# A change to a kernel

A Trainium2 kernel in raw Bass. Each change is traced through the code before it is run; then its result is given, and at the end why.

## The inputs

From the reference program:

~~~python
kernel_name = 'mk_sandwich_d2_jaxref_r8_2873a3'
~~~

The reference program's inputs, by name, type and shape:

~~~text
L0_attn_X: float32 [8, 256, 128]
L0_attn_Wq: float32 [128, 1024]
L0_attn_Wk: float32 [128, 256]
L0_attn_Wv: float32 [128, 256]
L0_attn_Wpost: float32 [1024, 128]
L0_ffn_router_w: float32 [128, 16]
L0_ffn_router_b: float32 [16]
L0_ffn_w1: float32 [16, 128, 256]
L0_ffn_b1: float32 [16, 256]
L0_ffn_w2: float32 [16, 256, 128]
L0_ffn_b2: float32 [16, 128]
L1_attn_ln_w: float32 [4, 128]
L1_attn_ln_b: float32 [4, 128]
L1_attn_in_w: float32 [4, 128, 644]
L1_attn_conv_w: float32 [4, 4, 384]
L1_attn_conv_b: float32 [4, 384]
L1_attn_dt_bias: float32 [4, 4]
L1_attn_A_log: float32 [4, 4]
L1_attn_Dp: float32 [4, 4]
L1_attn_norm_w: float32 [4, 256]
L1_attn_out_w: float32 [4, 256, 128]
L1_ffn_g1: float32 [128]
L1_ffn_be1: float32 [128]
L1_ffn_mix_w: float32 [128, 128]
L1_ffn_mix_b: float32 [128]
L1_ffn_g2: float32 [128]
L1_ffn_be2: float32 [128]
L1_ffn_router_w: float32 [128, 8]
L1_ffn_w1: float32 [8, 128, 512]
L1_ffn_b1: float32 [8, 512]
L1_ffn_w2: float32 [8, 512, 128]
L1_ffn_b2: float32 [8, 128]
~~~

## The kernel

This version passes the check below. Parts that the changes do not touch are left out, as marked.

~~~python
from contextlib import ExitStack
import concourse.bass as bass
from concourse import mybir
F32 = mybir.dt.float32
F32R = mybir.dt.float32r
ALU = mybir.AluOpType
ACT = mybir.ActivationFunctionType
AX = mybir.AxisListType
P = 128
EPS = 1e-5
def wait(eng, sem, value):
    if isinstance(value, int) and value <= 0:
        return
    eng.wait_ge(sem, value)
def rolled(eng, times, body):
    body(0)
    if times > 1:
        with eng.Fori(1, times) as i:
            body(i)
def chain(eng, sem, start=0):
    count = [start]
    def link(ins):
        count[0] += 1
        ins.then_inc(sem, 1)
        eng.wait_ge(sem, count[0])
    link.count = count
    return link
class Memory:
# ... lines 29 to 37 left out
    def sb(self, name, shape, dt=F32):
        return self.tensors.enter_context(self.nc.sbuf_tensor(name, shape, dt))
    def sem(self, name):
        if self.sems is None:
            return self.ctx.enter_context(self.nc.semaphore(name))
        self.sems.append(self.nc.alloc_semaphore(name=name))
        return self.sems[-1]
def layer_norm_stats(v, mem, name, src, ready=lambda t: None):
    bn, merged = mem.sem(name + "_bn"), mem.sem(name + "_merged")
    for half in range(2):
        tiles = range(8 * half, 8 * half + 8)
        for t in tiles:
            ready(t)
            v.bn_stats(mem.stats[:, t, :], src(t)).then_inc(bn, 1)
        v.wait_ge(bn, 8 * half + 8)
        for t in tiles:
            v.bn_aggr(mem.mv[:, t, :], mem.stats[:, t, :]).then_inc(merged, 1)
        v.wait_ge(merged, 8 * half + 8)
        v.tensor_scalar(mem.var[:, 8 * half:8 * half + 8], mem.mv[:, 8 * half:8 * half + 8, 1], EPS, None,
                        ALU.add).then_inc(mem.var_ready, 1)
def layer_norm_power(g, mem, rstd_ready):
    for half in range(2):
        cols = slice(8 * half, 8 * half + 8)
        g.wait_ge(mem.var_ready, half + 1)
        g.tensor_tensor(mem.rstd[:, cols], mem.var[:, cols], mem.neg_half[:, cols], ALU.pow).then_inc(rstd_ready, 1)
def attention(nc, mem, x_all, w):
    NB, TPB = 8, 2
    NT = NB * TPB
    G, W, E = 4, 4, 64
# ... lines 67 to 131 stand in the diff
    O = ps[:, 6, 0:256].rearrange("p (w e) -> p w e", w=W)
# ... lines 133 to 138 stand in the diff
    names = "qk_mm q_sb k_sb s_mm max_ready p_ready t_mm pT_act pT_dve o_mm r_ready a_ready aT_mm aT_sb"
    s = {n: mem.sem("a1_" + n) for n in names.split()}
    with nc.Block() as block:
        def steps(eng, emit, lag):
            def body(b):
                for j in range(STEPS):
                    def back(l, j=j):
                        if j >= l:
                            return b * STEPS + (j - l), j - l, b
                        if isinstance(b, int) and b == 0:
                            return None
                        return b * STEPS + (j - l), j - l + STEPS, b - 1
                    emit(back, (b, j))
# ... lines 152 to 158 left out
                        return None
                    return NB * STEPS + j - l, STEPS + j - l, NB - 1
                emit(back, None)
        @block.tensor
# ... lines 163 to 170 stand in the diff
                if st == 0:
                    last = pe.matmul(Kp, w["Wkk"][:, g, :, :].rearrange("p r e -> p (r e)"),
                                     nT[:, bass.ds(b * 256, 256)], start=True, stop=True)
                last.then_inc(s["qk_mm"], 1)
            def emit(back, here):
                now = back(0)
                if now:
                    k, j, b = now
                    if j + 1 < STEPS:
# ... lines 180 to 192 stand in the diff
                    pe.wait_ge(s["pT_act"], k2 + 1)
                    pe.wait_ge(s["pT_dve"], k2 + 1)
                    wait(pe, s["aT_sb"], k2)
                    for h in range(W):
                        for tt in range(TPB):
                            last = pe.matmul(O[:, h, :], pT[:, j2 % 2, tt, h, :],
                                             V[:, b2 * TPB + tt, j2 // 2, :], start=(tt == 0), stop=(tt == 1))
# ... lines 200 to 218 left out
        def _(a):
            def emit(back, here):
# ... lines 221 to 230 left out
                if back(1):
# ... lines 232 to 234 left out
                    a.copy(pT[:, j1 % 2, 0, :, :], T[:, 0, :, :]).then_inc(s["pT_act"], 1)
            steps(a, emit, 1)
        @block.vector
        def _(v):
            def copies(k, j, b):
# ... lines 240 to 248 stand in the diff
                    v.wait_ge(s["s_mm"], k + 1)
                    wait(v, s["p_ready"], k - 1)
                    v.tensor_reduce(nm[:, j % 2, :], S[:, j % 2, :, :], AX.X, ALU.max,
# ... lines 252 to 256 left out
                if back(2):
# ... lines 258 to 264 left out
                    v.tensor_tensor(At[:, j2 % 2, :].rearrange("p (w e) -> p w e", w=W), O,
                                    rden[:].rearrange("p (w o) -> p w o", o=1).broadcast_to([P, W, E]),
                                    ALU.mult).then_inc(s["a_ready"], 1)
# ... lines 268 to 272 left out
                if back(2):
                    v.wait_ge(s["aT_mm"], k2 + 1)
                    g, st = j2 // 2, j2 % 2
                    v.tensor_copy(AT[:, 2 * g:2 * g + 2, bass.ds(b2 * 256 + st * P, P)], ATp).then_inc(s["aT_sb"], 1)
            copies(0, 0, 0)
            steps(v, emit, 2)
    CH = NT // 4
    PTs = mem.stage_c
    r_all = mem.tokens_a
    n = {k: mem.sem("a2_" + k) for k in "p_mm p_sb pt_mm n_sb r_sb".split()}
# ... lines 283 to 320 stand in the diff
    mem.var_ready = mem.sem(name + "_var")
    def add(eng, q):
        eng.wait_ge(norm_step, 4 * q + 4)
        part = slice(4 * q, 4 * q + 4)
        return eng.tensor_tensor(x_all[:, part, :], x_all[:, part, :], r_all[:, part, :], ALU.add).then_inc(x_step, 1)
    with nc.Block() as block:
        @block.vector
        def _(v):
            layer_norm_stats(v, mem, name, lambda t: r_all[:, t, :])
            for t in range(16):
                v.wait_ge(rstd_ready, t // 8 + 1)
                v.tensor_scalar(r_all[:, t, :], r_all[:, t, :], mem.mv[:, t, 0:1], mem.rstd[:, t:t + 1],
                                ALU.subtract, ALU.mult).then_inc(norm_step, 1)
            for q in (2, 3):
                add(v, q)
            v.wait_ge(x_step, 4)
        @block.gpsimd
        def _(g):
            layer_norm_power(g, mem, rstd_ready)
            for q in (0, 1):
# ... lines 341 to 355 stand in the diff
        @block.vector
        def _(v):
            layer_norm_stats(v, mem, name, lambda t: x_all[:, t, :])
            def low(g):
                v.wait_ge(nT_sb, g + 1)
                v.wait_ge(high_sb, g + 1)
                v.tensor_tensor(parts[1][:, group(g)], nT[:, group(g)], parts[0][:, group(g)].bitcast(F32),
                                ALU.subtract).then_inc(low_sb, 1)
            for g in range(GROUPS):
                v.wait_ge(rstd_ready, g // 2 + 1)
                wait(v, nT_mm, g - 1)
                for u in range(4):
                    t = 4 * g + u
                    v.tensor_scalar(ntile[:, g % 2, u, :], x_all[:, t, :], mem.mv[:, t, 0:1], mem.rstd[:, t:t + 1],
                                    ALU.subtract, ALU.mult).then_inc(n_ready, 1)
                if parts and g:
                    low(g - 1)
            if parts:
                low(GROUPS - 1)
                v.wait_ge(low_sb, GROUPS)
            if add_to is not None:
                for g in range(GROUPS):
                    v.wait_ge(l_mm, g + 1)
                    tiles = add_to[:, 4 * g:4 * g + 4, :].rearrange("p t d -> p (t d)")
                    v.tensor_tensor(tiles, tiles, results[:, group(g)], ALU.add).then_inc(sum_sb, 1)
                v.wait_ge(sum_sb, GROUPS)
        @block.gpsimd
        def _(g):
            layer_norm_power(g, mem, rstd_ready)
        @block.tensor
        def _(pe):
# ... lines 387 to 395 stand in the diff
            for g in range(GROUPS):
                pe.wait_ge(n_ready, 4 * g + 4)
                wait(pe, nT_sb, g - 1)
                if parts:
                    wait(pe, high_sb, g - 1)
                for u in range(4):
                    last = pe.transpose(ps[:, g % 2, u * P:(u + 1) * P], ntile[:, g % 2, u, :], ident[:])
                last.then_inc(nT_mm, 1)
                if g:
                    product(g - 1)
            product(GROUPS - 1)
        @block.scalar
        def _(a):
            def copied(dst, g, done):
                if pre is None:
# ... lines 411 to 421 stand in the diff
    N = NT * experts
    def tile3(x):
        return x[:, 0:N].rearrange("p (t e) -> p t e", e=experts)
    def over_experts(x):
        return x.rearrange("p (t o) -> p t o", o=1).broadcast_to([P, NT, experts])
    L, above, equal, seen, gates = (tile3(x) for x in (mem.r_logits, mem.r_above, mem.r_equal, mem.r_seen, mem.gates))
    best = mem.best
    small = mem.r_small
    centred, exp_ready, gates_ready = (mem.sem(name + "_" + s) for s in ("centred", "exp_ready", "gates_ready"))
    cT_mm, cT_sb, b_mm, acc_ready = (mem.sem(name + "_" + s) for s in ("cT_mm", "cT_sb", "b_mm", "acc_ready"))
    best_ready = mem.sem(name + "_best")
    cT = mem.gatesT
    with nc.Block() as block:
        @block.vector
        def _(v):
            link = chain(v, mem.sem(name + "_route_step"))
# ... lines 438 to 443 left out
            for t in range(NT):
                v.max(best[:, t, :], L[:, t, :]).then_inc(best_ready, 1)
            v.wait_ge(best_ready, NT)
# ... lines 447 to 458 left out
            v.wait_ge(exp_ready, 1)
# ... lines 460 to 463 left out
            v.tensor_tensor(gates, gates, over_experts(small[:, 3, :]), ALU.mult).then_inc(gates_ready, 1)
        @block.scalar
        def _(a):
            a.wait_ge(centred, 1)
            a.activation(mem.r_exp[:, 0:N], mem.r_exp[:, 0:N], ACT.Exp).then_inc(exp_ready, 1)
            for q in range(4):
                a.wait_ge(cT_mm, q + 1)
                a.copy(cT[0:experts, q * 512:(q + 1) * 512], ps[0:experts, 3 + q % 2, :]).then_inc(cT_sb, 1)
            for q in range(4):
                a.wait_ge(b_mm, q + 1)
                a.copy(acc[:, 4 * q:4 * q + 4, :].rearrange("p t d -> p (t d)"), ps[:, 5 + q % 2, :]).then_inc(acc_ready, 1)
        @block.tensor
        def _(pe):
            pe.wait_ge(gates_ready, 1)
            for q in range(4):
                wait(pe, cT_sb, q - 1)
                for u in range(4):
                    last = pe.transpose(ps[0:experts, 3 + q % 2, u * P:(u + 1) * P], gates[:, 4 * q + u, :], ident[:])
                last.then_inc(cT_mm, 1)
            for q in range(4):
                pe.wait_ge(cT_sb, q + 1)
                wait(pe, acc_ready, q - 1)
                for u in range(4):
                    t = 4 * q + u
# ... lines 488 to 494 stand in the diff
    ps = mem.ps
    W1, W2, Hs = mem.W1, mem.W2, mem.hidden
    H = ps[:, 0:4, :].rearrange("p (s h) t -> p s h t", s=2)
    Y = ps[:, 4:6, :]
    w_in = [mem.sem(f"{name}_w_in{u}") for u in range(2)]
    h_mm, h_sb, y_mm, acc_done = (mem.sem(name + "_" + s) for s in ("h_mm", "h_sb", "y_mm", "acc_done"))
    w_split = mem.sem(name + "_w_split")
    bias, bias_ready = mem.bias, mem.sem(name + "_bias_ready")
    with nc.Block() as block:
        def steps(eng, emit):
            def body(i):
                for u in range(2):
                    for c in range(CH):
                        k = i * (2 * CH) + (u * CH + c)
                        if u == 0 and c == 0:
                            back = None if isinstance(i, int) and i == 0 else (k - 1, i - 1, 1, CH - 1)
                        else:
                            back = (k - 1, i, u if c else u - 1, c - 1 if c else CH - 1)
                        emit((k, i, u, c), back)
# ... lines 514 to 519 left out
        def _(sp):
            def body(i):
                for u in range(2):
                    wait(sp, y_mm, (i - 1) * (2 * CH) + (u + 1) * CH)
                    sp.dma_start(W1[:, u, :], w1[i, u, :, :] if isinstance(i, int) else w1[bass.ds(i, 1), u, :, :].rearrange("a p f -> p (a f)")).then_inc(w_in[u], 16)
                    w2v = w2[i, u, :, :].rearrange("(h p) d -> p h d", p=P) if isinstance(i, int) else \
                        w2[bass.ds(i, 1), u, :, :].rearrange("a (h p) d -> p (a h) d", p=P)
                    sp.dma_start(W2[:, u, :, :], w2v).then_inc(w_in[u], 16)
            rolled(sp, ROUNDS, body)
# ... lines 529 to 553 left out
        def _(a):
            def emit(now, back):
                if now:
                    k, i, u, c = now
                    a.wait_ge(h_mm, k + 1)
                    wait(a, y_mm, k - 1)
                    a.wait_ge(bias_ready, i * 2 + (u + 1))
                    for h in range(HALF):
                        last = a.activation(Hs[:, c % 2, h, :], H[:, c % 2, h, :], func,
                                            bias=bias[:, u, h:h + 1])
                    last.then_inc(h_sb, 1)
            steps(a, emit)
        @block.vector
        def _(v):
            def split(i, u):
# ... lines 569 to 571 left out
                v.tensor_tensor(W1l[:, u, :], W1[:, u, :], W1h[:, u, :].bitcast(F32), ALU.subtract).then_inc(w_split, 1)
            def copy_bias(i, u):
                v.tensor_copy(bias[:, u, :], b1T[:, bass.ds(i * 4 + u * 2, 2)]).then_inc(bias_ready, 1)
            def emit(now, back):
                if back:
# ... lines 577 to 579 left out
                    for t in range(4):
                        tok = 4 * c + t
                        last = v.scalar_tensor_tensor(out=acc[:, tok, :], in0=Y[:, c % 2, t * P:(t + 1) * P],
                                                      scalar=gate_of(tok, i, u), in1=acc[:, tok, :],
                                                      op0=ALU.mult, op1=ALU.add)
                    last.then_inc(acc_done, 1)
                    if c == 0 and not (isinstance(i, int) and i == ROUNDS - 1 and u == 1):
# ... lines 587 to 592 stand in the diff
            steps(v, emit)
def add_tokens(nc, mem, name, tokens, more):
    done = mem.sem(name + "_done")
    with nc.Block() as block:
        @block.vector
        def _(v):
            for q in range(4):
                part = slice(4 * q, 4 * q + 4)
                v.tensor_tensor(tokens[:, part, :], tokens[:, part, :], more[:, part, :], ALU.add).then_inc(done, 1)
            v.wait_ge(done, 4)
LOG1P = (0.9999999954, -0.4999990399, 0.3333000404, -0.2495455887, 0.1967811726, -0.153118631,
         0.1061426468, -0.05706420072, 0.0199071609, -0.003256378468)
C_DTB, C_A, C_DP, C_CW, C_CB, C_LNW, C_LNB = 0, 4, 8, 12, 24, 27, 28
C_ALL = 32
class Steps:
    def __init__(self, eng, sem, per):
        self.eng, self.sem, self.per = eng, sem, per
    def at(self, turn):
        self.turn, self.j = turn, 0
    def link(self, ins):
        self.mark(ins)
        self.join()
    def mark(self, ins):
        self.j += 1
        assert self.j <= self.per
        ins.then_inc(self.sem, 1)
    def join(self):
# ... lines 620 to 644 stand in the diff
                g.memset(m[:], 1.0).then_inc(mask_step, 1)
            g.memset(mem.eps4[:], 4 * EPS).then_inc(mask_step, 1)
            g.wait_ge(mask_step, 3)
            g.affine_select(out=mem.upto[:], in_=mem.upto[:], pattern=[[1, P]], compare_op=ALU.is_ge, fill=0.0,
                            base=0, channel_multiplier=-1).then_inc(masks, 1)
# ... lines 650 to 672 stand in the diff
    ps, ident = mem.ps, mem.ident
    xnp, dtp = ps[:, 0, :], ps[:, 0, 0:4 * Q]
    Xp = [ps[:, 1, :], ps[:, 2, :], ps[:, 1, :]]
# ... lines 676 to 681 left out
    tab, in_all, out_all = mem.layers, mem.in_all, mem.out_all
# ... lines 683 to 692 left out
    def schedule(eng, norm, front, tile, late):
# ... lines 694 to 698 left out
        def body(i):
# ... lines 700 to 731 left out
    with nc.Block() as block:
        @block.tensor
        def _(pe):
# ... lines 735 to 766 left out
            def tile(back):
# ... lines 768 to 786 left out
                if back(0):
                    k, q, u, M, i = back(0)
                    tok = slice(q * P, (q + 1) * P)
# ... lines 790 to 800 left out
                if back(0):
                    k, q, u, M, i = back(0)
                    tok = slice(q * P, (q + 1) * P)
# ... lines 804 to 898 left out
        def _(v):
# ... lines 900 to 918 left out
                    v.tensor_scalar(m.veps[:], m.mv[:, :, 1], EPS, None, ALU.add).then_inc(s["var_ready"], 1)
# ... lines 920 to 926 left out
            def front(M, i, u, piece):
                lc = m.lc[:, u, :]
                l = i // 2
                def conv(c):
                    v.wait_ge(s["x_sb"], M * 3 + (c + 1))
                    xc = m.xc[:, c, :].rearrange("p (b t) -> p b t", b=2)
                    for tap in range(3):
                        ins = v.scalar_tensor_tensor(out=xc, in0=mem.xp[:, c, :, tap:tap + 256],
# ... lines 935 to 1013 left out
            def late(back):
                if back(2):
# ... lines 1016 to 1018 left out
                    tok = (i % 2) * 8 + (u * 4 + q)
# ... lines 1020 to 1024 left out
        def _(g):
# ... lines 1026 to 1035 left out
                    g.tensor_tensor(m.rstd[:], m.veps[:], mem.neg_half[:, 0:Q], ALU.pow).then_inc(s["rstd_ready"], 1)
# ... lines 1037 to 1039 left out
            def tile(back):
                if back(1):
# ... lines 1042 to 1044 left out
                    g.tensor_tensor(m.y2[:, q % 2, :], m.y1[:, q % 2, :], m.g[:, u, q, :], ALU.mult).then_inc(s["y2_ready"], 1)
                if back(0):
# ... lines 1047 to 1051 left out
                    g.tensor_tensor(heads(m.dtx[:, q % 2, :]), heads(m.xB[:, q % 2, 0:256]), over(m.sp[:, u, q, :], 64),
                                    ALU.mult).then_inc(s["dtx_ready"], 1)
                    if q % 2 == 0:
# ... lines 1055 to 1057 left out
                        g.tensor_tensor(heads(m.dtxw[:]), heads(m.dtx[:, q % 2, :]), over(m.ec[:, q % 2, 4:8], 64),
                                        ALU.mult).then_inc(s["dtxw_ready"], 1)
# ... lines 1060 to 1066 left out
                if back(0):
# ... lines 1068 to 1070 left out
                    g.tensor_tensor(heads(m.y0[:, q % 2, :]), heads(m.xB[:, q % 2, 0:256]),
                                    over(m.Dp[:, u, :], 64), ALU.mult).then_inc(s["y0_ready"], 1)
            schedule(g, norm, front, tile, lambda back: None)
def normalise(nc, mem, name, src, dst):
    rstd_ready, done = mem.sem(name + "_rstd"), mem.sem(name + "_done")
    mem.var_ready = mem.sem(name + "_var")
    with nc.Block() as block:
        @block.vector
        def _(v):
            layer_norm_stats(v, mem, name, lambda t: src[:, t, :])
            for t in range(16):
                v.wait_ge(rstd_ready, t // 8 + 1)
                v.tensor_scalar(dst[:, t, :], src[:, t, :], mem.mv[:, t, 0:1], mem.rstd[:, t:t + 1],
                                ALU.subtract, ALU.mult).then_inc(done, 1)
            v.wait_ge(done, 16)
        @block.gpsimd
        def _(g):
            layer_norm_power(g, mem, rstd_ready)
# ... lines 1089 to 1091 left out
    mem.hidden = mem.sb(name + "_hidden", [P, 2, 2, 512])
    mem.W1h, mem.W1l = mem.sb(name + "_W1h", [P, 2, 256], F32R), mem.sb(name + "_W1l", [P, 2, 256], F32R)
    return mem.sb(name + "_high", [P, 2048], F32R), mem.sb(name + "_low", [P, 2048], F32R)
def program(nc, t, out):
    with ExitStack() as ctx:
        mem = Memory(nc, ctx)
        NT = 16
        x_all = mem.sb("x_all", [P, NT, P])
        mem.ps = ctx.enter_context(nc.psum_tensor("ps", [P, 8, 512], F32))
        mem.big_a = mem.sb("big_a", [P, 2048])
        mem.tokens_b = mem.sb("tokens_b", [P, NT, P])
        mem.tokens_a = mem.sb("tokens_a", [P, NT, P])
        mem.ident = mem.sb("ident", [P, P])
# ... lines 1105 to 1111 stand in the diff
        mem.best, mem.r_small, mem.gatesT = mem.sb("best", [P, NT, 8]), mem.sb("r_small", [P, 4, NT]), mem.sb("gatesT", [16, NT * P])
        mem.keep = {e: mem.sb(f"keep{e}", [P, NT * e]) for e in (16, 8)}
        mem.layers, mem.layer_rows = mem.sb("layers", [P, 4, C_ALL]), mem.sb("layer_rows", [P, 3, 4, 4])
        mem.in_all, mem.out_all = mem.sb("in_all", [P, 4, 644]), mem.sb("out_all", [P, 8, P])
        mem.upto, mem.after, mem.eps4 = mem.sb("upto", [P, P]), mem.sb("after", [P, P]), mem.sb("eps4", [P, 1])
        mem.xp = mem.sb("xp", [P, 3, 2, 259])
        mem.W1, mem.W2 = mem.sb("W1", [P, 2, 256]), mem.sb("W2", [P, 2, 2, P])
        mem.bias = mem.sb("bias", [P, 2, 2])
        w["router0"], w["router1"] = mem.sb("router0", [P, 16]), mem.sb("router1", [P, 8])
        w["mix_w"], w["mix_b"], w["ones"] = mem.sb("mix_w", [P, P]), mem.sb("mix_b", [1, P]), mem.sb("ones", [1, P])
        w["rb0"] = mem.sb("rb0", [P, 16])
# ... lines 1123 to 1129 stand in the diff
        ident_zero = mem.sem("ident_zero")
        out_done = mem.sem("out_done")
        mem.phase()
        w["Wq"] = mem.sb("Wq", [P, 1024])
# ... lines 1134 to 1141 stand in the diff
        mem.big_b, mem.big_c = mem.sb("big_b", [P, 8 * 2048]), mem.sb("big_c", [P, 4096])
        vector_rows, at = [], {}
        place = [0, 0]
        def vector(name, tile, src):
# ... lines 1146 to 1154 left out
        vector("conv_b", 1, t["L1_attn_conv_b"].rearrange("l (c p) -> (l c) p", p=P))
        vector("ln_w", 1, t["L1_attn_ln_w"])
        vector("ln_b", 1, t["L1_attn_ln_b"])
        vector("norm_w", 1, t["L1_attn_norm_w"].rearrange("l (c p) -> (l c) p", p=P))
        b1_at = [0, 32]
        vec_in_n = 16 * (len(vector_rows) + 7)
        with nc.Block() as block:
            @block.sync
            def _(sp):
                sp.dma_start(x_all[:], t["L0_attn_X"].rearrange("b (t p) d -> p (b t) d", p=P)).then_inc(mem.x_in, 16)
                sp.dma_start(w["Wv"][:], t["L0_attn_Wv"]).then_inc(w["attn_in"], 16)
                wk = t["L0_attn_Wk"].rearrange("d (g e) -> d g e", g=4)
                for r in range(2):
                    sp.dma_start(w["Wkk"][:, :, r, :], wk).then_inc(w["attn_in"], 16)
                sp.dma_start(w["Wq"][:], t["L0_attn_Wq"]).then_inc(w["attn_in"], 16)
                sp.dma_start(w["Wpost"][:], t["L0_attn_Wpost"].rearrange("(c p) d -> p c d", p=P)).then_inc(w["attn_in"], 16)
                sp.wait_ge(rows_zero, 2)
                for tile, at, src in vector_rows:
                    n = src.shape[0]
                    sp.dma_start(rows[tile][at:at + n, :], src).then_inc(mem.vec_in, 16)
                sp.dma_start(w["router0"][:], t["L0_ffn_router_w"]).then_inc(mem.vec_in, 16)
                sp.dma_start(w["router1"][:], t["L1_ffn_router_w"]).then_inc(mem.vec_in, 16)
                sp.dma_start(w["rb0"][:], t["L0_ffn_router_b"].rearrange("(o e) -> o e", o=1).broadcast_to([P, 16])).then_inc(mem.vec_in, 16)
                sp.dma_start(w["b2_0"][:], t["L0_ffn_b2"]).then_inc(mem.vec_in, 16)
# ... lines 1179 to 1195 stand in the diff
                    v.memset(rows[i][:], 0.0).then_inc(rows_zero, 1)
                v.memset(w["ones"][:], 1.0)
                for e in (16, 8):
                    v.memset(mem.keep[e][:], 1.0).then_inc(keep_zero, 1)
                v.wait_ge(keep_zero, 2)
                for e in (16, 8):
                    v.memset(mem.keep[e][:].rearrange("p (t e) -> p t e", e=e)[:, :, 0:1], 0.0).then_inc(keep_zero, 1)
                v.wait_ge(keep_zero, 4)
            @block.gpsimd
            def _(g):
                g.memset(mem.neg_half[:], -0.5)
                g.memset(mem.ident[:], 0.0).then_inc(ident_zero, 1)
                g.wait_ge(ident_zero, 1)
                g.affine_select(out=mem.ident[:], in_=mem.ident[:], pattern=[[-1, P]], compare_op=ALU.not_equal,
                                fill=1.0, base=0, channel_multiplier=1).then_inc(mem.consts_ready, 1)
        attention(nc, mem, x_all, w)
# ... lines 1212 to 1227 stand in the diff
        mem.m = m = Buffers()
        m.lc = mem.sb("m_lc", [P, 2, C_ALL])
        m.Dp = mem.sb("m_Dp", [P, 2, 4])
        m.Wx = mem.sb("m_Wx", [P, 2, 384])
        m.stats = mem.sb("m_stats", [P, 4, 6])
        m.mv = mem.sb("m_mv", [P, 4, 2])
        m.veps = mem.sb("m_veps", [P, 4])
        m.rstd = mem.sb("m_rstd", [P, 4])
# ... lines 1236 to 1247 left out
        m.sp = mem.sb("m_sp", [P, 2, 4, 4])
        m.a = mem.sb("m_a", [P, 2, 4, 4])
        m.am = mem.sb("m_am", [P, 2, 4, P])
        m.E = mem.sb("m_E", [P, 2, 512])
# ... lines 1252 to 1272 left out
        parts = mixture_buffers(mem, "f")
# ... lines 1274 to 1289 left out
            def _(sp):
                sp.dma_start(out.rearrange("b (t p) d -> p (b t) d", p=P), x_all[:]).then_inc(out_done, 16)
                sp.wait_ge(out_done, 16)
# ... lines 1293 to 1314 left out
~~~

## The check

Each version is built for the chip and then run in the instruction-level simulator with its race detector on. The run must end, and the outputs must be finite and agree with the reference within bounds. A version can fail by a data race, a semaphore race, a deadlock, NaN or inf, wrong values, a read of memory that it has not written, or a refusal by the build. The simulator fills memory that was never written with NaN and refuses most reads of bytes that still belong to an earlier tile.

## Change 1, to the kernel above

~~~diff
--- before.py
+++ after.py
@@ -67,65 +67,11 @@
     ps = mem.ps
     nT = mem.big_a[:, 0:NT * P]
     AT = mem.big_b[:].rearrange("p (c t) -> p c t", c=8)
-    V = mem.big_c[:, 0:NT * G * E].rearrange("p (t g e) -> p t g e", t=NT, g=G)
+    V = mem.big_c[:].rearrange("p (t g e) -> p t g e", t=NT, g=G)
     ident = mem.ident
     rstd = mem.rstd[:]
-    var_ready, rstd_ready = mem.sem("a0_var_ready"), mem.sem("a0_rstd_ready")
-    mem.var_ready = var_ready
-    n_ready, nT_mm, nT_sb, v_mm, v_sb = (mem.sem("a0_" + s) for s in ("n_ready", "nT_mm", "nT_sb", "v_mm", "v_sb"))
-    ntile = mem.stage_a[:, :, 0, :]
-    nTtile = mem.stage_b
-    with nc.Block() as block:
-        @block.vector
-        def _(v):
-            v.wait_ge(mem.x_in, 16)
-            layer_norm_stats(v, mem, "a0", lambda t: x_all[:, t, :])
-            v.wait_ge(rstd_ready, 2)
-            def body(i):
-                for u in range(2):
-                    t = i * 2 + u
-                    wait(v, nT_mm, t - 1)
-                    v.tensor_scalar(ntile[:, u, :], x_all[:, t, :], mem.mv[:, bass.ds(t, 1), 0], rstd[:, bass.ds(t, 1)],
-                                    ALU.subtract, ALU.mult).then_inc(n_ready, 1)
-            rolled(v, NT // 2, body)
-        @block.gpsimd
-        def _(g):
-            g.wait_ge(mem.consts_ready, 1)
-            layer_norm_power(g, mem, rstd_ready)
-        @block.tensor
-        def _(pe):
-            pe.wait_ge(mem.consts_ready, 1)
-            pe.wait_ge(w["attn_in"], w["attn_in_n"])
-            def v_matmul(t, u):
-                pe.wait_ge(nT_sb, 2 * t + 2)
-                wait(pe, v_sb, t - 1)
-                pe.matmul(ps[:, 2 + u, 0:G * E], nTtile[:, u, :], w["Wv"][:], start=True, stop=True).then_inc(v_mm, 1)
-            def body(i):
-                for u in range(2):
-                    t = i * 2 + u
-                    pe.wait_ge(n_ready, t + 1)
-                    wait(pe, nT_sb, 2 * t - 2)
-                    pe.transpose(ps[:, u, 0:P], ntile[:, u, :], ident[:]).then_inc(nT_mm, 1)
-                    if u > 0 or not isinstance(i, int):
-                        v_matmul(t - 1, 1 - u)
-            rolled(pe, NT // 2, body)
-            v_matmul(NT - 1, 1)
-        @block.scalar
-        def _(a):
-            def v_copy(t, u):
-                a.wait_ge(v_mm, t + 1)
-                a.copy(V[:, t, :, :].rearrange("p g e -> p (g e)"), ps[:, 2 + u, 0:G * E]).then_inc(v_sb, 1)
-            def body(i):
-                for u in range(2):
-                    t = i * 2 + u
-                    a.wait_ge(nT_mm, t + 1)
-                    wait(a, v_mm, t - 1)
-                    a.copy(nTtile[:, u, :], ps[:, u, 0:P]).then_inc(nT_sb, 1)
-                    a.copy(nT[:, bass.ts(t, P)], ps[:, u, 0:P]).then_inc(nT_sb, 1)
-                    if u > 0 or not isinstance(i, int):
-                        v_copy(t - 1, 1 - u)
-            rolled(a, NT // 2, body)
-            v_copy(NT - 1, 1)
+    normalised_transposes(nc, mem, "a0", x_all, nT, None, G * E, [(None, w["Wv"][:])], w["attn_in"], w["attn_in_n"],
+                          to=mem.big_c)
     STEPS = G * TPB
     S = ps[:, 0:4, :].rearrange("p b (w t) -> p (b w) t", t=256).rearrange("p (s w) t -> p s w t", s=2)
     T = ps[:, 4:6, :].rearrange("p b (w s) -> p b w s", w=W)
@@ -133,6 +79,7 @@
     ATp = ps[:, 6, 256:512].rearrange("p (c s) -> p c s", c=2)
     Qp, Kp = ps[:, 7, 0:256].rearrange("p (c s) -> p c s", c=2), ps[:, 7, 256:512]
     Q, K = mem.Q, mem.K
+    Ql, Kl = mem.Ql, mem.Kl
     pr, pT = mem.probs, mem.probsT
     At = mem.Atile
     nm, den, rden = mem.nm, mem.den, mem.rden
@@ -163,8 +110,8 @@
         def _(pe):
             def project(k, j, b):
                 g, st = j // 2, j % 2
-                wait(pe, s["q_sb"], k)
-                wait(pe, s["k_sb"], b * G + (j + 1) // 2)
+                wait(pe, s["q_sb"], 2 * k)
+                wait(pe, s["k_sb"], b * (2 * G) + (j + 1) // 2 * 2)
                 for c in range(2):
                     last = pe.matmul(Qp[:, c, :], w["Wq"][:, (g * 2 + c) * P:(g * 2 + c + 1) * P],
                                      nT[:, bass.ds(b * 256 + st * P, P)], start=True, stop=True)
@@ -180,13 +127,17 @@
                         project(k + 1, j + 1, b)
                     elif not (isinstance(b, int) and b == NB - 1):
                         project(k + 1, 0, b + 1)
-                    pe.wait_ge(s["q_sb"], k + 1)
-                    pe.wait_ge(s["k_sb"], b * G + (j // 2 + 1))
+                    pe.wait_ge(s["q_sb"], 2 * k + 2)
+                    pe.wait_ge(s["k_sb"], b * (2 * G) + (j // 2 + 1) * 2)
                     wait(pe, s["p_ready"], k - 1)
                     for h in range(W):
                         o, c = 64 * (h % 2), h // 2
-                        last = pe.matmul(S[:, j % 2, 2 * (h % 2) + c, :], Q[o:o + 64, j % 2, c, :], K[o:o + 64, (j // 2) % 2, :],
-                                         start=True, stop=True)
+                        scores = S[:, j % 2, 2 * (h % 2) + c, :]
+                        qh, ql = (x[o:o + 64, j % 2, c, :] for x in (Q, Ql))
+                        kh, kl = (x[o:o + 64, (j // 2) % 2, :] for x in (K, Kl))
+                        pe.matmul(scores, qh, kh, start=True, stop=False)
+                        pe.matmul(scores, ql, kh, start=False, stop=False)
+                        last = pe.matmul(scores, qh, kl, start=False, stop=True)
                     last.then_inc(s["s_mm"], 1)
                 if back(2):
                     k2, j2, b2 = back(2)
@@ -240,9 +191,15 @@
                 wait(v, s["s_mm"], k - 1)
                 v.wait_ge(s["qk_mm"], k + 1)
                 v.tensor_copy(Q[:, j % 2, :, :], Qp).then_inc(s["q_sb"], 1)
+                v.wait_ge(s["q_sb"], 2 * k + 1)
+                v.tensor_tensor(Ql[:, j % 2, :, :], Qp, Q[:, j % 2, :, :].bitcast(F32), ALU.subtract).then_inc(s["q_sb"], 1)
                 if j % 2 == 0:
                     wait(v, s["s_mm"], k - 2)
-                    v.tensor_scalar(K[:, (j // 2) % 2, :], Kp, E ** -0.5, None, ALU.mult).then_inc(s["k_sb"], 1)
+                    Kh = K[:, (j // 2) % 2, :]
+                    v.tensor_scalar(Kh, Kp, E ** -0.5, None, ALU.mult).then_inc(s["k_sb"], 1)
+                    v.wait_ge(s["k_sb"], b * (2 * G) + (j // 2 * 2 + 1))
+                    v.scalar_tensor_tensor(out=Kl[:, (j // 2) % 2, :], in0=Kp, scalar=E ** -0.5, in1=Kh.bitcast(F32),
+                                           op0=ALU.mult, op1=ALU.subtract).then_inc(s["k_sb"], 1)
             def emit(back, here):
                 if back(0):
                     k, j, b = back(0)
@@ -283,38 +240,38 @@
     with nc.Block() as block:
         @block.tensor
         def _(pe):
-            def body(c):
+            def transposes(c):
+                pe.wait_ge(n["p_sb"], c + 1)
+                wait(pe, n["r_sb"], c - 1)
+                for u in range(4):
+                    last = pe.transpose(ps[:, 2 + c % 2, u * P:(u + 1) * P], PTs[:, c % 2, u * P:(u + 1) * P], ident[:])
+                last.then_inc(n["pt_mm"], 1)
+            for c in range(CH):
+                wait(pe, n["p_sb"], c - 1)
                 for h in range(8):
-                    last = pe.matmul(ps[:, 0, :], w["Wpost"][:, h, :], AT[:, h, bass.ds(c * 512, 512)],
+                    last = pe.matmul(ps[:, c % 2, :], w["Wpost"][:, h, :], AT[:, h, c * 512:(c + 1) * 512],
                                      start=(h == 0), stop=(h == 7))
                 last.then_inc(n["p_mm"], 1)
-                pe.wait_ge(n["p_sb"], c + 1)
-                wait(pe, n["r_sb"], c * 4)
-                for u in range(4):
-                    last = pe.transpose(ps[:, 1 + u, 0:P], PTs[:, u * P:(u + 1) * P], ident[:])
-                last.then_inc(n["pt_mm"], 1)
-            rolled(pe, CH, body)
+                if c:
+                    transposes(c - 1)
+            transposes(CH - 1)
         @block.scalar
         def _(a):
-            def body(c):
+            for c in range(CH):
                 a.wait_ge(n["p_mm"], c + 1)
-                wait(a, n["pt_mm"], c)
-                a.copy(PTs[:], ps[:, 0, :]).then_inc(n["p_sb"], 1)
-            rolled(a, CH, body)
+                wait(a, n["pt_mm"], c - 1)
+                a.copy(PTs[:, c % 2, :], ps[:, c % 2, :]).then_inc(n["p_sb"], 1)
         @block.vector
         def _(v):
-            def body(c):
-                for u in range(4):
-                    t = c * 4 + u
-                    v.tensor_scalar(r_all[:, t, :], x_all[:, t, :], mem.mv[:, bass.ds(t, 1), 0], rstd[:, bass.ds(t, 1)],
-                                    ALU.subtract, ALU.mult).then_inc(n["n_sb"], 1)
+            for t in range(NT):
+                v.tensor_scalar(r_all[:, t, :], x_all[:, t, :], mem.mv[:, t, 0:1], rstd[:, t:t + 1],
+                                ALU.subtract, ALU.mult).then_inc(n["n_sb"], 1)
+            v.wait_ge(n["n_sb"], NT)
+            for c in range(CH):
                 v.wait_ge(n["pt_mm"], c + 1)
-                v.wait_ge(n["n_sb"], c * 4 + 4)
-                for u in range(4):
-                    t = c * 4 + u
-                    v.tensor_tensor(r_all[:, t, :], r_all[:, t, :], ps[:, 1 + u, 0:P], ALU.add).then_inc(n["r_sb"], 1)
-            rolled(v, CH, body)
-            v.wait_ge(n["r_sb"], NT)
+                tiles = r_all[:, 4 * c:4 * c + 4, :].rearrange("p t d -> p (t d)")
+                v.tensor_tensor(tiles, tiles, ps[:, 2 + c % 2, :], ALU.add).then_inc(n["r_sb"], 1)
+            v.wait_ge(n["r_sb"], CH)
     add_layer_norm(nc, mem, "a3", r_all, x_all)
 def add_layer_norm(nc, mem, name, r_all, x_all):
     rstd_ready, norm_step, x_step = mem.sem(name + "_rstd"), mem.sem(name + "_norm"), mem.sem(name + "_x")
@@ -341,15 +298,17 @@
                 add(g, q)
             g.wait_ge(x_step, 4)
 def normalised_transposes(nc, mem, name, x_all, nT, parts, width, products, weights_in, weights_n, pre=None,
-                          add_to=None):
+                          add_to=None, to=None):
     GROUPS = 4
     ps, ident = mem.ps, mem.ident
     mem.var_ready = mem.sem(name + "_var_ready")
     rstd_ready = mem.sem(name + "_rstd_ready")
-    n_ready, nT_mm, nT_sb, high_sb, low_sb, l_mm, sum_sb = (
-        mem.sem(name + "_" + s) for s in ("n_ready", "nT_mm", "nT_sb", "high_sb", "low_sb", "l_mm", "sum_sb"))
+    n_ready, nT_mm, nT_sb, high_sb, low_sb, l_mm, sum_sb, copy_sb = (
+        mem.sem(name + "_" + s) for s in ("n_ready", "nT_mm", "nT_sb", "high_sb", "low_sb", "l_mm", "sum_sb", "copy_sb"))
     ntile = mem.stage_a
     results = ps[:, 2:6, :].rearrange("p b t -> p (b t)")
+    rounds = max(1, 16 * width // 2048)
+    assert rounds <= 2
     def group(g):
         return slice(g * 512, (g + 1) * 512)
     with nc.Block() as block:
@@ -387,9 +346,12 @@
             pe.wait_ge(weights_in, weights_n)
             def product(g):
                 pe.wait_ge(nT_sb, g + 1)
+                if rounds > 1:
+                    wait(pe, copy_sb, g - 1)
                 for t in range(4 * g, 4 * g + 4):
                     for j, (still, moving) in enumerate(products):
-                        last = pe.matmul(results[:, t * width:(t + 1) * width],
+                        at = t * width % 2048
+                        last = pe.matmul(results[:, at:at + width],
                                          nT[:, t * P:(t + 1) * P] if still is None else still,
                                          moving, start=(j == 0), stop=(j == len(products) - 1))
                 last.then_inc(l_mm, 1)
@@ -411,11 +373,19 @@
                     a.copy(dst, ps[:, g % 2, :]).then_inc(done, 1)
                 else:
                     a.activation(dst, ps[:, g % 2, :], ACT.Identity, bias=pre[1], scale=pre[0]).then_inc(done, 1)
+            def results_out(g):
+                n = 4 * width
+                a.wait_ge(l_mm, g + 1)
+                a.copy(to[:, g * n:(g + 1) * n], results[:, g * n % 2048:g * n % 2048 + n]).then_inc(copy_sb, 1)
             for g in range(GROUPS):
                 a.wait_ge(nT_mm, g + 1)
                 copied(nT[:, group(g)], g, nT_sb)
                 if parts:
                     copied(parts[0][:, group(g)], g, high_sb)
+                if to is not None and g:
+                    results_out(g - 1)
+            if to is not None:
+                results_out(GROUPS - 1)
 def route(nc, mem, name, experts, top, normalised, bias, b2, acc):
     NT = 16
     ps, ident = mem.ps, mem.ident
@@ -488,7 +458,7 @@
                     last = pe.matmul(ps[:, 5 + q % 2, u * P:(u + 1) * P], cT[0:experts, t * P:(t + 1) * P], b2,
                                      start=True, stop=True)
                 last.then_inc(b_mm, 1)
-def mixture(nc, mem, name, parts, acc, w1, w2, b1T, gate_of, func):
+def mixture(nc, mem, name, parts, acc, w1, w2, b1T, gate_of, func, first=None):
     ROUNDS, CH, HALF = 8, 4, 2
     xh, xl = parts
     W1h, W1l = mem.W1h, mem.W1l
@@ -587,6 +557,8 @@
                         split(i + u, 1 - u)
                     if c == CH - 1:
                         copy_bias(i + 1, u)
+            if first:
+                first(v)
             split(0, 0)
             for u in range(2):
                 copy_bias(0, u)
@@ -620,25 +592,29 @@
         self.eng.wait_ge(self.sem, self.turn * self.per + self.j)
     def end(self):
         assert self.j == self.per, (self.j, self.per)
-def mamba_constants(nc, mem, t, cols, at):
-    L = 4
-    tab, in_all, out_all = mem.layers, mem.in_all, mem.out_all
-    zeroed, loaded, step, mask_step = (mem.sem("mc_" + s) for s in ("zeroed", "loaded", "step", "mask_step"))
-    exp_ready, masks = mem.sem("mc_exp"), mem.sem("mc_masks")
-    raw = mem.layer_rows
+def layers_in(sp, mem, t, loaded):
+    for i, name in enumerate(("dt_bias", "A_log", "Dp")):
+        sp.dma_start(mem.layer_rows[:, i, :, :], t["L1_attn_" + name].rearrange("(o l) h -> o l h", o=1).broadcast_to(
+            [P, 4, 4])).then_inc(loaded, 16)
+    sp.dma_start(mem.in_all[:], t["L1_attn_in_w"].rearrange("l d e -> d l e")).then_inc(loaded, 16)
+    sp.dma_start(mem.out_all[:], t["L1_attn_out_w"].rearrange("l (c p) d -> p (l c) d", p=P)).then_inc(loaded, 16)
+def columns_and_masks(nc, mem, rows, cols, vec_in_n):
+    exp_ready, masks, mask_step = mem.sem("mc_exp"), mem.sem("mc_masks"), mem.sem("mc_mask_step")
+    vec_mm, vec_sb = mem.sem("vec_mm"), mem.sem("vec_sb")
     with nc.Block() as block:
-        @block.sync
-        def _(sp):
-            for i, name in enumerate(("dt_bias", "A_log", "Dp")):
-                sp.dma_start(raw[:, i, :, :], t["L1_attn_" + name].rearrange("(o l) h -> o l h", o=1).broadcast_to(
-                    [P, L, 4])).then_inc(loaded, 16)
-            sp.dma_start(in_all[:], t["L1_attn_in_w"].rearrange("l d e -> d l e")).then_inc(loaded, 16)
-            sp.dma_start(out_all[:], t["L1_attn_out_w"].rearrange("l (c p) d -> p (l c) d", p=P)).then_inc(loaded, 16)
-            sp.wait_ge(loaded, 5 * 16)
+        @block.tensor
+        def _(pe):
+            pe.wait_ge(mem.vec_in, vec_in_n)
+            for i in range(2):
+                pe.transpose(mem.ps[:, i, 0:P], rows[i][:], mem.ident[:]).then_inc(vec_mm, 1)
         @block.scalar
         def _(a):
-            a.wait_ge(loaded, 5 * 16)
-            a.activation(raw[:, 1, :, :], raw[:, 1, :, :], ACT.Exp).then_inc(exp_ready, 1)
+            for i in range(2):
+                a.wait_ge(vec_mm, i + 1)
+                a.copy(cols[i][:], mem.ps[:, i, 0:P]).then_inc(vec_sb, 1)
+            a.wait_ge(mem.layers_loaded, 5 * 16)
+            a.activation(mem.layer_rows[:, 1, :, :], mem.layer_rows[:, 1, :, :], ACT.Exp).then_inc(exp_ready, 1)
+            a.wait_ge(exp_ready, 1)
         @block.gpsimd
         def _(g):
             for m in (mem.upto, mem.after):
@@ -650,23 +626,21 @@
             g.affine_select(out=mem.after[:], in_=mem.after[:], pattern=[[-1, P]], compare_op=ALU.is_gt, fill=0.0,
                             base=0, channel_multiplier=1).then_inc(masks, 1)
             g.wait_ge(masks, 2)
-        @block.vector
-        def _(v):
-            link = chain(v, step)
-            v.wait_ge(mem.vec_sb, 2)
-            link(v.memset(tab[:], 0.0))
-            link(v.memset(mem.xp[:], 0.0))
-            link(v.tensor_scalar(tab[:, :, C_CW:C_CW + 12], at["conv_w"].rearrange("p (l k) -> p l k", l=L), 0.5, None, ALU.mult))
-            link(v.tensor_scalar(tab[:, :, C_CB:C_CB + 3], at["conv_b"].rearrange("p (l k) -> p l k", l=L), 0.5, None, ALU.mult))
-            link(v.tensor_copy(tab[:, :, C_LNW], at["ln_w"]))
-            link(v.tensor_copy(tab[:, :, C_LNB], at["ln_b"]))
-            v.wait_ge(loaded, 5 * 16)
-            link(v.tensor_copy(tab[:, :, C_DTB:C_DTB + 4], raw[:, 0, :, :]))
-            link(v.tensor_copy(tab[:, :, C_DP:C_DP + 4], raw[:, 2, :, :]))
-            v.wait_ge(exp_ready, 1)
-            link(v.tensor_scalar(tab[:, :, C_A:C_A + 4], raw[:, 1, :, :], -1.0, None, ALU.mult))
-            for c in range(2 * L):
-                link(v.tensor_scalar(out_all[:, c, :], out_all[:, c, :], at["norm_w"][:, c:c + 1], None, ALU.mult))
+def mamba_constants(v, mem, at):
+    L = 4
+    tab, out_all, raw = mem.layers, mem.out_all, mem.layer_rows
+    link = chain(v, mem.sem("mc_step"))
+    link(v.memset(tab[:], 0.0))
+    link(v.memset(mem.xp[:], 0.0))
+    link(v.tensor_scalar(tab[:, :, C_CW:C_CW + 12], at["conv_w"].rearrange("p (l k) -> p l k", l=L), 0.5, None, ALU.mult))
+    link(v.tensor_scalar(tab[:, :, C_CB:C_CB + 3], at["conv_b"].rearrange("p (l k) -> p l k", l=L), 0.5, None, ALU.mult))
+    link(v.tensor_copy(tab[:, :, C_LNW], at["ln_w"]))
+    link(v.tensor_copy(tab[:, :, C_LNB], at["ln_b"]))
+    link(v.tensor_copy(tab[:, :, C_DTB:C_DTB + 4], raw[:, 0, :, :]))
+    link(v.tensor_copy(tab[:, :, C_DP:C_DP + 4], raw[:, 2, :, :]))
+    link(v.tensor_scalar(tab[:, :, C_A:C_A + 4], raw[:, 1, :, :], -1.0, None, ALU.mult))
+    for c in range(2 * L):
+        link(v.tensor_scalar(out_all[:, c, :], out_all[:, c, :], at["norm_w"][:, c:c + 1], None, ALU.mult))
 def mamba(nc, mem, xm):
     UNITS, Q = 16, 4
     IN = 644
@@ -1105,7 +1079,7 @@
         mem.neg_half = mem.sb("neg_half", [P, NT])
         mem.stats = mem.sb("stats", [P, NT, 6])
         mem.mv, mem.var, mem.rstd = mem.sb("mv", [P, NT, 2]), mem.sb("var", [P, NT]), mem.sb("rstd", [P, NT])
-        mem.stage_a, mem.stage_b = mem.sb("stage_a", [P, 2, 4, P]), mem.sb("stage_b", [P, 2, P])
+        mem.stage_a = mem.sb("stage_a", [P, 2, 4, P])
         w = {}
         mem.r_logits, mem.r_above, mem.r_equal, mem.r_seen, mem.r_exp, mem.gates = (
             mem.sb(n, [P, 256]) for n in ("r_logits", "r_above", "r_equal", "r_seen", "r_exp", "gates"))
@@ -1123,7 +1097,7 @@
         w["b2_0"], w["b2_1"] = mem.sb("b2_0", [16, P]), mem.sb("b2_1", [8, P])
         rows = [mem.sb(f"rows{i}", [P, P]) for i in range(2)]
         cols = [mem.sb(f"cols{i}", [P, P]) for i in range(2)]
-        mem.vec_in, mem.vec_mm, mem.vec_sb = mem.sem("vec_in"), mem.sem("vec_mm"), mem.sem("vec_sb")
+        mem.vec_in, mem.layers_loaded = mem.sem("vec_in"), mem.sem("layers_loaded")
         rows_zero, keep_zero = mem.sem("rows_zero"), mem.sem("keep_zero")
         mem.x_in, mem.consts_ready = mem.sem("x_in"), mem.sem("consts_ready")
         w["attn_in"], w["attn_in_n"] = mem.sem("attn_in"), 5 * 16
@@ -1134,8 +1108,9 @@
         w["Wkk"] = mem.sb("Wkk", [P, 4, 2, 64])
         w["Wv"] = mem.sb("Wv", [P, 256])
         w["Wpost"] = mem.sb("Wpost", [P, 8, P])
-        mem.stage_c = mem.sb("stage_c", [P, 512])
-        mem.Q, mem.K = mem.sb("Q", [P, 2, 2, P]), mem.sb("K", [P, 2, 256])
+        mem.stage_c = mem.sb("stage_c", [P, 2, 512])
+        mem.Q, mem.K = mem.sb("Q", [P, 2, 2, P], F32R), mem.sb("K", [P, 2, 256], F32R)
+        mem.Ql, mem.Kl = mem.sb("Ql", [P, 2, 2, P], F32R), mem.sb("Kl", [P, 2, 256], F32R)
         mem.probs, mem.probsT = mem.sb("probs", [P, 2, 4, 256]), mem.sb("probsT", [P, 2, 2, 4, P])
         mem.Atile = mem.sb("Atile", [P, 2, 256])
         mem.nm, mem.den, mem.rden = mem.sb("nm", [P, 2, 4]), mem.sb("den", [P, 2, 4]), mem.sb("rden", [P, 4])
@@ -1179,17 +1154,7 @@
                 sp.dma_start(w["mix_w"][:], t["L1_ffn_mix_w"]).then_inc(mem.vec_in, 16)
                 sp.dma_start(w["mix_b"][:], t["L1_ffn_mix_b"].rearrange("(o d) -> o d", o=1)).then_inc(mem.vec_in, 16)
                 sp.dma_start(w["b2_1"][:], t["L1_ffn_b2"]).then_inc(mem.vec_in, 16)
-            @block.tensor
-            def _(pe):
-                pe.wait_ge(mem.consts_ready, 1)
-                pe.wait_ge(mem.vec_in, vec_in_n)
-                for i in range(2):
-                    pe.transpose(mem.ps[:, i, 0:P], rows[i][:], mem.ident[:]).then_inc(mem.vec_mm, 1)
-            @block.scalar
-            def _(a):
-                for i in range(2):
-                    a.wait_ge(mem.vec_mm, i + 1)
-                    a.copy(cols[i][:], mem.ps[:, i, 0:P]).then_inc(mem.vec_sb, 1)
+                layers_in(sp, mem, t, mem.layers_loaded)
             @block.vector
             def _(v):
                 for i in range(2):
@@ -1212,16 +1177,17 @@
         mem.end_phase()
         nT, acc = mem.big_a[:], mem.tokens_a
         mem.phase()
+        columns_and_masks(nc, mem, rows, cols, vec_in_n)
         parts = mixture_buffers(mem, "e")
         normalised_transposes(nc, mem, "e0", x_all, nT, parts, 16, [(None, w["router0"][:])], mem.vec_in, vec_in_n)
         route(nc, mem, "e1", 16, 4, True, w["rb0"][:], w["b2_0"][:], acc)
         gates0 = mem.gates[:, 0:NT * 16]
         mixture(nc, mem, "e2", parts, acc, t["L0_ffn_w1"].rearrange("(i u) h f -> i u h f", u=2),
                 t["L0_ffn_w2"].rearrange("(i u) f h -> i u f h", u=2), cols[0][:, b1_at[0]:b1_at[0] + 36],
-                lambda tok, i, u: gates0[:, bass.ds(i * 2 + (tok * 16 + u), 1)], ACT.Gelu)
+                lambda tok, i, u: gates0[:, bass.ds(i * 2 + (tok * 16 + u), 1)], ACT.Gelu,
+                first=lambda v: mamba_constants(v, mem, at))
         add_layer_norm(nc, mem, "e3", acc, x_all)
         mem.end_phase()
-        mamba_constants(nc, mem, t, cols, at)
         xm = mem.tokens_a
         normalise(nc, mem, "m0", x_all, xm)
         mem.phase()
~~~

### Trace

1. Hunks in order.
 - attention: the `a0` block goes and `normalised_transposes(..., to=mem.big_c)` replaces it. V becomes all of big_c.
 - Scores: Ql and Kl are added, three matmuls go into each slice of S, q_sb counts two per turn and k_sb two per group.
 - a2: the loops are unrolled, with PSUM banks 0-1 for products and 2-3 for transposes, and two slots of PTs.
 - normalised_transposes: `to`, `copy_sb` and `rounds`.
 - mixture: a `first` hook.
 - Mamba constants: split into `layers_in`, `columns_and_masks` and `mamba_constants(v, ...)`.
 - program: stage_b goes, stage_c doubles, Q and K become F32R, layers_loaded replaces vec_mm and vec_sb, and the setup block loses its tensor and scalar parts.

2. Waits that left with the removed a0 block: `v.wait_ge(mem.x_in, 16)`, `g.wait_ge(mem.consts_ready, 1)`, `pe.wait_ge(mem.consts_ready, 1)`, and `pe.wait_ge(w["attn_in"], ...)`. The last survives as `pe.wait_ge(weights_in, weights_n)` with attn_in and 80. The others need new closers.

3. consts_ready: is ident written before the first PE transpose? GpSimd issues the neg_half memset, then the `affine_select` on ident, and later the pow of `layer_norm_power`, which increments rstd_ready. Vector waits `v.wait_ge(rstd_ready, g // 2 + 1)` and then increments n_ready. PE waits `pe.wait_ge(n_ready, 4 * g + 4)`, so 4 at g=0. Each Q7 core runs its shares in order, and completion needs all eight cores, so the pow's increment comes after ident is written. neg_half is read on the engine that wrote it, with the `ident_zero` wait in between. Closed by the rstd_ready chain.

4. x_in: who orders the load of x_all before the first read? The writer is `sp.dma_start(x_all[:], ...).then_inc(mem.x_in, 16)`. The first reader is now the vector body of normalised_transposes, whose first line is `layer_norm_stats(v, mem, name, lambda t: x_all[:, t, :])`. No `ready` argument is given, so its default returns nothing, and the first instruction is `v.bn_stats(mem.stats[:, 0, :], x_all[:, 0, :])`. Nothing in that body before it waits.

5. Could the setup block cover it? Its vector part does memsets and waits on keep_zero 2 and 4. Its sync part waits on `rows_zero, 2` only and issues DMAs; the new `layers_in` adds five more issues and no wait. Its GpSimd part waits on ident_zero. None waits on x_in, attn_in or vec_in. The end of a Block may line up the engines, but the sync engine has then only issued its DMAs. The Trainium skill's DMA page says that DMA data is known to have landed only when the completion semaphore has its full increment. The program itself follows this elsewhere: `sp.wait_ge(out_done, 16)` for the output, and `pe.wait_ge(weights_in, weights_n)` for weights loaded in this same setup block.

6. Could another semaphore order it indirectly? PE waits attn_in at 80, but that wait is PE's and not vector's. PE's signals to vector (nT_mm) come after bn_stats. The rows_zero wait on sync points from vector to sync, the wrong way. The attention prologue, printed whole, has no wait either. So the x_all DMA and bn_stats of tile 0 are unordered on every schedule: 8 KiB per partition is written by DMA while vector reads 512 bytes of it per tile.

7. Remaining places: V product. Width 256 gives rounds = 4096 // 2048 = 2. Group 0 fills columns 0-1023 (banks 2-3), group 1 fills 1024-2047, and group 2 returns to 0 after `wait(pe, copy_sb, g - 1)` = 1; group 3 waits for 2. `results_out(3)` reads 1024:2048 and writes big_c 3072:4096. V has 16·4·64 = 4096 columns. Consistent.

8. Projection counts. project(1,1,0) waits q_sb 2, so both reads of Qp are done, and k_sb (2//2)*2 = 2. project(2,2,0) waits q_sb 4 and k_sb 2. project(8,0,1) waits q_sb 16 and k_sb 8; batch 0 gives 4 groups of 2 = 8. The vector self-waits are 2k+1 and 8b + (j//2*2+1), e.g. 1, 3, 5, 7 for b=0. Every value is reached.

9. Score accumulation. h=0 and h=2 fill the two halves of one bank, h=1 and h=3 those of the next. Each three-matmul group ends before the next group in that bank starts, so a start that clears the bank's bits harms no open group. Ql is overwritten after s_mm k-1 and Kl after k-2, both past the last reader of the slot. Each subtract has one PSUM input, which the PSUM page allows to VectorE.

10. a2: p_mm at c=2 waits p_sb 1 before reusing bank 0. transposes(2) waits p_sb 3 and r_sb 1 before bank 2. The scalar copy at c=2 waits pt_mm 1 before slot 0. Vector waits n_sb 16, then pt_mm c+1. No overlap.

11. Constants: scalar waits `layers_loaded` at 5*16 and then `exp_ready`, the last of its in-order work, so cols and layer_rows are finished before that engine leaves the block. vec_sb has no waiter, but the cols copies precede the Exp on ScalarE, which is strict FIFO. `first(v)` runs on vector before split(0, 0) and links each step. The `at` inside the sync loop is local to that function, so the lambda keeps the dict. No fault here.

12. Space grows by 2+2+2 KiB less 1 KiB for stage_b; the total is not formed here.

13. Weighing: the one fault is the dropped `v.wait_ge(mem.x_in, 16)`. It is met at the very first instruction after setup. If the data is late the reader would also see unwritten bytes, but the missing order holds on every schedule, so the race detector is expected to name it first: the x_all load against bn_stats. The residual doubt is whether the end of a Block also settles outstanding DMAs, which no printed line shows.

Verdict before the run: it fails with a data race (chance of passing: 7 in 100).

### Result

The version failed with a data race.

~~~text
RaceCondition: Single-core race (core 0)
READ(x_all) without proper synchronization with prior op WRITE(x_all) that updates x_in to 16, but this READ only waited on x_in >= 0. The prior op is SDMA packets on HWDGE queue of SP (qSPDynamicHW) engines 0,1,2,3,4,5,6,7,8,9,10,11,12,13,14,15 (#0 on engine 0).
Prior Instruction I-52 :  SP DMACopy out=[dt.float32@x_all_set:[[2048, 128], [128, 16], [1, 128]]] in=[dt.float32@in_L0_attn_X_dram_set:[[512, 32], [16384, 16], [1, 512]]] queue=qSPDynamicHW mode=Copy oob_is_err=True cce_op=AluOpType.bypass single_packet=False dst_dge_shape=(262144, 4, 512, 16, 1048576, 32, 0, 1) ant_dge_precooked=False  update:S[x_in]+=16
Current Instruction I-118 : DVE BNStats out=[dt.float32@stats_set:[[96, 128], [1, 6]]] in=[dt.float32@x_all_set:[[2048, 128], [1, 128]]]  update:S[a0_bn]++1
~~~

## Trying a fix

Step 4 found it: `I-118`, the `DVE BNStats` of `a0_bn`, reads `x_all` at x_in >= 0, while `I-52` updates `x_in` to 16. The setup block's vector part must wait for 16. Its GpSimd part gets the `consts_ready` wait, also removed with the old block.

~~~diff
--- before.py
+++ after.py
@@ -1167,4 +1167,5 @@
                     v.memset(mem.keep[e][:].rearrange("p (t e) -> p t e", e=e)[:, :, 0:1], 0.0).then_inc(keep_zero, 1)
                 v.wait_ge(keep_zero, 4)
+                v.wait_ge(mem.x_in, 16)
             @block.gpsimd
             def _(g):
@@ -1174,4 +1175,5 @@
                 g.affine_select(out=mem.ident[:], in_=mem.ident[:], pattern=[[-1, P]], compare_op=ALU.not_equal,
                                 fill=1.0, base=0, channel_multiplier=1).then_inc(mem.consts_ready, 1)
+                g.wait_ge(mem.consts_ready, 1)
         attention(nc, mem, x_all, w)
         mem.end_phase()
~~~

Vector passes `x_in` at 16 before any `bn_stats`, so the whole load has landed. GpSimd passes `consts_ready` before its pow, so the chain to PE covers `ident`. Both counts are reached by work already issued, and neither wait can deadlock. No space is added. A fault hidden behind the early stop, in the F32R score operands, the deferred layer loads or the SBUF total, remains the main risk. Chance of passing: 84 in 100.

The patched version passed the check.

The run confirms that `v.wait_ge(mem.x_in, 16)` in the setup block cures the race, and that the SBUF total and the F32R operands pass; it was not run on a chip. The GpSimd wait was not tested alone, and by the reading in step 3 the order was there without it. The layer loads are not deferred, as the try calls them: the change issues them earlier, in the setup block. The cause's "must wait for 16" is too narrow on the place: the vector body of `normalised_transposes` could hold the wait too. The change is kept whole.

## Why change 1 failed

The rule is that of the Trainium skill's DMA page: a DMA's data is known to have landed only once its completion semaphore has the full increment. Before the change, the first line of the `a0` vector body supplied that wait, and the later readers of `x_all` followed it.

A chip is exposed too: by that page nothing else orders the read behind the load, so the statistics could come from stale bytes. That is not run.

The trace in hindsight. Steps 4 to 6 decided it. The first result settles the doubt of step 13: the end of the Block did not order the DMA for the checker.

Recounted and holding: step 7, 16·256 // 2048 = 2 rounds and 16·4·64 = 4096 columns; step 8, 4 groups of 2 = 8; step 12, 2+2+2 less 1 KiB; step 6, one load of 16·128·4 bytes per partition, which is 8 KiB.

Step 11's remark on `at` rests partly on left-out lines of `vector`. Steps 7 to 11 named no second fault, and the patched version met none. The total that step 12 left open fits, since that version was built.

To carry over. When a block is replaced by a call to a shared helper, list each wait of the old block and find the wait, or the chain of waits, that now gives the same order; look at an input DMA's wait in particular, since the helper's other callers come after that wait has been made.
